# A change to a kernel

A Trainium2 kernel in raw Bass. Each change is traced through the code before it is run; then its result is given, and at the end why.

## The inputs

From the reference program:

~~~python
kernel_name = 'mk_cond_resid_d4_seqx_r4_10edf6'
~~~

The reference program's inputs, by name, type and shape:

~~~text
x: float32 [32, 64, 512]
itok_Bx257_0_4111: int32 [32, 257]
itok_B_37_3939: int32 [32]
itok_B_0_7: int32 [32]
itok_B_0_3: int32 [32]
itok_B_0_6: int32 [32]
L0_cond_Wq: float32 [512, 512]
L0_cond_Wk: float32 [256, 512]
L0_cond_Wv: float32 [256, 512]
L0_cond_Wo: float32 [512, 512]
L0_cond_q_norm_scale: float32 [64]
L0_cond_k_norm_scale: float32 [64]
L0_cond_k_blocks: float32 [4112, 4, 16, 64]
L0_cond_v_blocks: float32 [4112, 4, 16, 64]
L1_cond_weights: float32 [8, 64, 64]
L2_cond_W_base: float32 [512, 512]
L2_cond_Wt: float32 [512, 512]
L2_cond_A: float32 [4, 16, 512]
L2_cond_B_w: float32 [4, 512, 16]
L2_cond_Wp: float32 [512, 512]
L2_cond_scaling: float32 [4]
L3_cond_W: float32 [512, 512]
L3_cond_A: float32 [8, 16, 512]
L3_cond_Bm: float32 [8, 512, 16]
L3_cond_scalings: float32 [8]
~~~

## The kernel

This version passes the check below. Parts that the changes do not touch are left out, as marked.

~~~python
import concourse.bass as bass
from concourse import mybir
from contextlib import ExitStack
def paged_attention_mix_lora(nc, A):
    f32, fr = mybir.dt.float32, mybir.dt.float32r
    i32, u32 = mybir.dt.int32, mybir.dt.uint32
    ALU = mybir.AluOpType
    ACT = mybir.ActivationFunctionType
    AX = mybir.AxisListType
    NSEQ, NPAIR = 32, 16
    ROW = 516
    NROWS = 4112 * 16
    NSTEP = 128
    NB, NT = 5, 3
    BIG = 1e30
    EPS = 1e-6
    MAGIC = 12582912.0
    TWO_PI = (6.28125, 0.0019350051879882812, 3.0199159819e-07)
# ... lines 19 to 25 stand in the diff
        kn_d = nc.dram_tensor("kn_d", [2048, ROW], f32, kind="Internal").ap()
        ix_d = nc.dram_tensor("ix_d", [2, 32, 320], f32, kind="Internal").ap()
        g2_d = nc.dram_tensor("g2_d", [64, 512], f32, kind="Internal").ap()
        g3_d = nc.dram_tensor("g3_d", [128, 512], f32, kind="Internal").ap()
        e_d = nc.dram_tensor("e_d", [32, 128, 128], f32, kind="Internal").ap()
        class Area:
            def __init__(self, t, start, size):
                self.t, self.at, self.end = t, start, start + size
            def take(self, n):
                a, self.at = self.at, self.at + n
                assert self.at <= self.end, (self.at, self.end)
                return self.t[:, a:a + n]
        top, top_r = Area(M, 0, SIZE), Area(MR, 0, SIZE_R)
        def area(n, whole=top, views=2):
            a = whole.at
            whole.take(n)
            return [Area(whole.t, a, n) for _ in range(views)]
# ... lines 43 to 52 stand in the diff
        def v3(ap, a):
            return ap.rearrange("p (a b) -> p a b", a=a)
        def v4(ap, a, b):
            return ap.rearrange("p (a b c) -> p a b c", a=a, b=b)
# ... lines 57 to 71 stand in the diff
        sc23, eps = cst_a.take(2), cst_a.take(1)
        bm = cst_a.take(4)
        ones = cst_a.take(128)
        RQ = v3(cst_a.take(128), 16)
        SSQ = v3(cst_a.take(128), 16)
        G = [v3(g_b.take(1032), 2) for _ in range(NB)]
        N = [g_b.take(516) for _ in range(NT)]
        ES = M[:, g_b.at - 4096:g_b.at].rearrange("p (c k r) -> p c k r", c=32, k=4)
        TE = g_a.take(1024).rearrange("p (o e b) -> p o e b", o=16, e=2)
        TI = v3(g_a.take(96), 3)
        offt = v3(g_a.take(512), 16)
        v0, v4 = v3(g_a.take(512), 16), v3(g_a.take(512), 16)
        XA, XB = v3(g_a.take(192), 2), v3(g_a.take(192), 2)
        Xt = v3(g_a.take(176), 2)
        eq = v3(g_a.take(960), 6)
        junk = [g_a.take(96) for _ in range(6)]
# ... lines 88 to 94 left out
        s4, ridx = g_a.take(1).bitcast(i32), g_a.take(2).bitcast(u32)
# ... lines 96 to 101 left out
        WKVhl = [v3(r_a.take(2048), 4) for _ in range(2)]
        WQhl = [v3(r_a.take(2048), 4) for _ in range(2)]
        NX = 6
        xhl = [[v3(ar.take(512), 4) for _ in range(2)] for ar in (r_a, r_a, wo_b, wo_b, wo_b, wo_b)]
        xraw = [v3(x_a.take(512), 4) for _ in range(2)]
        kk = [t_a.take(256) for _ in range(2)]
        ta, tb = [t_a.take(256) for _ in range(2)], [t_a.take(256) for _ in range(2)]
        sm, sqk, sqq = t_a.take(256), t_a.take(256), t_a.take(512)
        nq = [v3(t_a.take(64), 8) for _ in range(5)]
        t_a.take(192)
        NROW = 4
        rows = [t_a.take(516) for _ in range(NROW)]
        tabk = [v3(s_a.take(128), 2) for _ in range(2)]
        small = [[s_a.take(4) for _ in range(7)] for _ in range(2)]
        t_c.take(512)
        ang = t_c.take(512)
        U, K = v3(t_c.take(1024), 2), v3(t_c.take(1024), 2)
        p_c.take(2304)
        first = [p_c.take(512) for _ in range(4)]
        wtR, wptR, w3R, wbR = (v3(qn_b.take(2048), 4) for _ in range(4))
        split = [[c_b.take(512) for _ in range(4)] for _ in range(2)]
        a2t, b2t = v3(p_a.take(256), 4), v3(p_a.take(256), 4)
        a3t, g3 = v3(p_a.take(512), 4), p_a.take(512)
# ... lines 125 to 147 stand in the diff
        tabq = v3(p_b.take(128), 2)
        taq, tbq, smq = p_b.take(512), p_b.take(512), p_b.take(512)
        Gs = ring(p_b, 2, 512)
        xn = ring(p_b, 2, 512)
        Er = ring(p_b, 2, 256)
        osv = ring(p_b, 2, 512)
        sem = {n: ctx.enter_context(nc.semaphore("done_" + n)) for n in ("T", "A", "V", "G")}
        queue = {n: [] for n in ("T", "A", "V", "G", "S")}
        place = {n: {} for n in ("T", "A", "V", "G", "S")}
        now = [0.0]
        def job(eng, name, waits, fn, at=None):
            queue[eng].append((now[0] if at is None else at, name, waits, fn))
        class Transfers:
            def __init__(self, name):
                self.sem, self.n = ctx.enter_context(nc.semaphore(name)), 0
            def go(self, eng, waits, fn, at=None):
                self.n += 16
                queue[eng].append((now[0] if at is None else at, None, waits, lambda e, s=self.sem: fn(e).then_inc(s, 16)))
                return (self, self.n)
        def in_order():
            for eng, jobs in queue.items():
                jobs.sort(key=lambda j: j[0])
                for _, name, _, _ in jobs:
# ... lines 171 to 173 left out
        def emit(eng, e):
            seen = {}
            for _, name, waits, fn in queue[eng]:
# ... lines 177 to 181 left out
                ins = fn(e)
                if name is not None:
                    ins.then_inc(sem[eng], 1)
        def load(name, dst, src, waits=(), at=None):
            return Transfers(name).go("S", list(waits), lambda e: e.dma_start(dst, src), at)
        def copy(dst, src):
            return lambda e: e.activation(dst, src, ACT.Copy)
        def sub(dst, a, b):
            return lambda e: e.tensor_tensor(dst, a, b.bitcast(f32), ALU.subtract)
# ... lines 191 to 198 left out
        def mm(e, out, l, r, start, stop):
            return e.matmul(out, l, r, start=start, stop=stop)
        plan, clock = {}, 7.2
        for name in ("F2T KV0 G2T KV1 KV2 Q0 Q1 KV3 C0 Q2 KV4 C1 KV5 C2 Q3 KV6 C3 KV7 F3T Q4 KV8 H G2 Q5 KV9 F2tr Q6 KV10 turn "
                     "E0 E1 E2 E3 KV11 Q7 KV12 Q8 KV13 Q9 KV14 KV15 Q10 Q11 Q12 Q13 Q14 KT0 KT1 Q15 end").split():
            plan[name] = clock
# ... lines 205 to 212 stand in the diff
        ld_b2 = load("ld_b2", b2t, A["b2t"], at=-7)
        ld_wpt = load("ld_wpt", wptR, A["wpt"], at=-6)
        ld_w3 = load("ld_w3", w3R, A["w3t"], at=0)
        ld_wb = load("ld_wb", wbR, A["wb"], at=0)
        ld_a3 = load("ld_a3", a3t, A["a3t"], at=0)
        ld_g3 = load("ld_g3", g3, A["g3"], at=0)
        ld_sc = load("ld_sc", sc23, A["sc23"], at=0)
        ld_seq = load("ld_seq", seq[0:1, :], A["seq"], at=0)
        xld = [Transfers(f"ld_x{i}") for i in range(2)]
        ld_x = {}
        def load_x(j):
            ld_x[j] = xld[j % 2].go("S", [("V", ("xl", j - 2))] if j >= 2 else [("G", "ones")],
                                    lambda e: e.dma_start(xraw[j % 2], A["xT"][j]), (-18.1, -15, -5)[j] if j < 3 else plan[f"KV{j}"] - 14)
        for k in range(4):
            d = load(f"ld_wkv{k}", first[k], A["wkv"][:, k, :], at=-18 + 0.1 * k)
            job("A", ("wkvh", k), [d], copy(WKVhl[0][:, k, :], first[k]), 8.3 + 0.7 * k)
            job("GGVV"[k], ("wkvl", k), [("A", ("wkvh", k))], sub(WKVhl[1][:, k, :], first[k], WKVhl[0][:, k, :]), 8.5 + 0.9 * k)
        for k in range(4):
            d = load(f"ld_wq{k}", first[k], A["wq"][:, k, :], [("GGVV"[k], ("wkvl", k))], -4)
            job("A", ("wqh", k), [d], copy(WQhl[0][:, k, :], first[k]), (17.1, 17.15, 20, 20)[k])
            job("GGVV"[k], ("wql", k), [("A", ("wqh", k))], sub(WQhl[1][:, k, :], first[k], WQhl[0][:, k, :]),
# ... lines 234 to 241 left out
        job("V", "ridx", [("V", "s4")], tt(ridx, s4.to_broadcast([128, 2]), cR, ALU.add))
        rg = Transfers("rg")
        rg.go("G", [("V", "ridx")], lambda e: e.indirect_dma_start(
            R, None, A["tabw"], bass.IndirectOffsetOnAxis(ap=ridx[:, 0:1], axis=0)))
        got_R = rg.go("G", [], lambda e: e.indirect_dma_start(
            W5[0:32, :], None, A["tabw"], bass.IndirectOffsetOnAxis(ap=ridx[0:32, 1:2], axis=0)))
# ... lines 248 to 253 left out
        job("V", "thr", [], ts(thr, kvrow, -1.0, 256.0, ALU.mult, ALU.add))
        job("V", "posf", [ld_inv], ts(posf, kvp, tcol, None, ALU.add), 3.2)
        job("V", "bit", [("V", "an")], ts(bit, an, 1.0, None, ALU.min))
        job("V", "kvm", [("V", "krm")], lambda e: e.tensor_copy(kvm, krm))
        job("V", "nbit", [("V", "bit")], ts(nbit, bit, -1.0, 1.0, ALU.mult, ALU.add))
        kvb = kvm.unsqueeze(1).to_broadcast([128, 16, 32])
        job("V", "ang", [("V", "posf")], tt(ang.rearrange("p (j f) -> p j f", j=16),
                                            posf.unsqueeze(2).to_broadcast([128, 16, 32]),
                                            inv.unsqueeze(1).to_broadcast([128, 16, 32]), ALU.mult), 3.3)
        I2P = 0.15915494309189535
        job("V", "u0", [("V", "ang")], ts(U[:, 0, :], ang, I2P, None, ALU.mult), 3.9)
        job("V", "u1", [], ts(U[:, 1, :], ang, I2P, 0.25, ALU.mult, ALU.add), 4.2)
        job("V", "k0", [("V", "u1")], ts(K, U, MAGIC, None, ALU.add), 4.5)
# ... lines 267 to 269 left out
        job("V", "r1", [("V", "k1")], stt(U, K, -TWO_PI[0], ang.unsqueeze(1).to_broadcast([128, 2, 512]),
                                          ALU.mult, ALU.add), 5.7)
# ... lines 272 to 283 left out
        job("V", "Rf", [got_R], lambda e: e.tensor_copy(Rf, R))
        job("V", "W5f", [], lambda e: e.tensor_copy(W5f[0:32, :], W5[0:32, :]))
# ... lines 286 to 298 left out
        job("V", "Wb", [("T", "wrow")], lambda e: e.tensor_copy(Wb, bank[5][:, 0:160]))
# ... lines 300 to 305 left out
        greatest.free = {}
# ... lines 307 to 318 left out
        src, dst, width = XA, XB, 96
        prev = "X1"
        for n, s in enumerate((8, 4, 2, 1)):
# ... lines 322 to 327 left out
            src, dst = dst, src
# ... lines 329 to 336 left out
        def f2t(h):
            def fn(e):
                for k in (2 * h, 2 * h + 1):
                    i = mm(e, bank[7][0:64, :], a2t[:, k, :], wtR[:, k, :], k == 0, k == 3)
                return i
# ... lines 342 to 359 left out
        for k in range(4):
            now[0] = plan[f"C{k}"] - 5
            sp = split[k % 2]
            free = [("T", ("C", k - 2))] if k >= 2 else []
# ... lines 364 to 422 left out
        e_done = tabw.go("S", [("A", ("Fe", 3))], lambda e: e.dma_start(
# ... lines 424 to 433 left out
        def split_x(j):
            s = xhl[j % NX]
            t = (8.2, 11.7, 16.5)[j] if j < 3 else plan[f"KV{j}"] - 5
            free = [("T", ("Q", j - NX))] if j >= NX else []
            job("A", ("xh", j), [ld_x[j]] + free, copy(s[0], xraw[j % 2]), t)
            job("V", ("xl", j), [("A", ("xh", j))], sub(s[1], xraw[j % 2], s[0]), t + 0.6)
        def proj(j, W, b):
            def fn(e):
                s = xhl[j % NX]
                for k in range(4):
                    for n, (p, q) in enumerate(COMBOS):
                        i = mm(e, bank[b][:, :], s[p][:, k, :], W[q][:, k, :], k == 0 and n == 0, k == 3 and n == 2)
                return i
# ... lines 447 to 450 left out
        def newton(pre, n, t, u, ss, vv, rt, r0, na, nb, rr, scale, waits, free):
            job("A", (pre + "rt", n), waits + free + [("G", "eps")], lambda e: e.activation(rt, ss, ACT.Sqrt, bias=eps, scale=1.0 / 64), t + 0.7)
            job("V", (pre + "vv", n), waits + free, ts(vv, ss, 1.0 / 64, EPS, ALU.mult, ALU.add), u)
# ... lines 454 to 457 left out
        def tile_kv(j):
# ... lines 459 to 466 left out
            free = [("V", ("Ak", j - 2)), ("G", ("Bk", j - 2))] if before else []
# ... lines 468 to 483 left out
            job("V", ("s0", j), [("G", ("Bk", j)), ("V", ("Ak", j))] + ([("V", ("rmk", j - 1))] if j else []),
                tt(s4_[:, :, 0:32], a4[:, :, 0:32], b4[:, :, 32:64], ALU.add), t + 5.1)
            job("V", ("s1", j), [], tt(s4_[:, :, 32:64], a4[:, :, 32:64], b4[:, :, 0:32], ALU.add), t + 5.3)
            job("V", ("rmk", j), [("V", ("s1", j)), ("V", ("krr", j))] + wrote,
                tt(v3(row[:, 0:256], 4), s4_, rr.unsqueeze(2).to_broadcast([128, 4, 64]), ALU.mult), t + 5.6)
            kn_done[j] = knw[j % NROW].go("S", [("V", ("rmk", j)), ("A", ("evv", j)), ("G", ("ones", NROW - 1))],
                                    lambda e: e.dma_start(kn_d[128 * j:128 * j + 128, :], row), t + 7)
        def tile_q(j):
            t = plan[f"Q{j}"]
            b = 0 if j in (11, 13, 15) else 1
            free = [("A", ("evv", 15) if j == 11 else ("evq", j - 2 if j > 11 else j - 1))] if j else []
            job("T", ("Q", j), [("G", ("wql", 1)), ("V", ("wql", 3))] + free, proj(j, WQhl, b), t)
            job("A", ("evq", j), [("T", ("Q", j))] + ([("T", "G2"), ("G", ("P3l", 3))] if j >= 8 else [("T", "G2T")]), copy(qn[:, j, :], bank[b][:, :]), t + 2.7)
            job("A", ("sqq", j), [("A", ("evq", j))] + ([("V", ("ssq", j - 1))] if j else []),
                lambda e: e.activation(sqq, qn[:, j, :], ACT.Square), t + 2.7)
            job("V", ("ssq", j), [("A", ("sqq", j))],
                lambda e: e.tensor_reduce(SSQ[:, j, :], v3(sqq, 8), AX.X, ALU.add), t + 3.8)
        def norm_q(h):
            t = plan[f"Q{8 * h + 7}"] + 4.5
            half = slice(8 * h, 8 * h + 8)
            newton("q", h, t, 1012 if h else t, SSQ[:, half], *nq, RQ[:, half], -0.0625, [("V", ("ssq", 8 * h + 7))], [("V", ("qrr", 0))] if h else [])
        def rope_q(j, t, early=None, steps=(1, 1, 2.5, 2.5)):
            free = [("V", ("q1", j - 1))] if j else pre_end
            job("G", ("tabqA", j), [("A", "sin"), ("V", "scl2")] + free, table(tabq[:, 0], j, 0, sc4, 1), early or t)
# ... lines 508 to 511 left out
            job("V", ("Aq", j), [("G", ("tabqB", j)), ("A", ("evq", j))] + free, tt(a8, q8, bc(0), ALU.mult), t + steps[0])
            job("V", ("Bq", j), [], tt(b8, q8, bc(1), ALU.mult), t + steps[1])
            job("V", ("q0", j), [("V", ("Bq", j))] + ([("V", ("rmq", j - 1))] if j else []),
                tt(s8[:, :, 0:32], a8[:, :, 0:32], b8[:, :, 32:64], ALU.add), t + steps[2])
            job("V", ("q1", j), [], tt(s8[:, :, 32:64], a8[:, :, 32:64], b8[:, :, 0:32], ALU.add), t + steps[2])
            job("V", ("rmq", j), [("V", ("q1", j)), ("V", ("qrr", j // 8))],
# ... lines 518 to 529 left out
        def turn(e):
            b = bank[7]
            for n in range(4):
                w, c = n // 2, n % 2
                e.transpose(b[:, 32 * n:32 * n + 32], Y32[0:32, w, 128 * c:128 * c + 128], ident[0:32, 0:32])
            for h in range(2):
                i = mm(e, b[64 * h:64 * h + 64, 128:160], Y32[0:32, 1, 256:320], ident[0:32, 0:32], True, True)
            return i
        now[0] = plan["turn"]
# ... lines 539 to 553 stand in the diff
        def gather_new(b):
            for c in range(2):
                patched[b] = gs[b % NB].go("G", [cached[b], *kn_all],
# ... lines 557 to 567 stand in the diff
        for k in range(4):
            buf = (stage + [G[NB - 1][:, n, 0:512] for n in range(2)])[k]
            d = load(f"ld_wo{k}", buf, A["wo"][:, k, :], [e_done], plan["KV15"] + 10)
            job("A", ("woh", k), [d, ("T", ("Q", 15))], copy(WOhl[0][:, k, :], buf), 1016 + 2.5 * k)
# ... lines 572 to 579 stand in the diff
            job("G", ("z0", n), [], lambda e, n=n: e.memset(zT[n], 0.0), plan["KV15"] + 11)
        w1ld = [Transfers(f"w1ld{i}") for i in range(2)]
        eld = [Transfers(f"eld{i}") for i in range(2)]
        gld = [Transfers(f"gld{i}") for i in range(2)]
        xnld = [Transfers(f"xnld{i}") for i in range(2)]
        outs = [Transfers(f"outs{i}") for i in range(2)]
        w1_in, e_in, g_in, xn_in, out_of = {}, {}, {}, {}, {}
        def value(e, n, hi):
            return e.value_load(seq[0:1, n:n + 1], min_val=0, max_val=hi)
        def load_pair(j):
            s = j % 2
            xn_in[j] = xnld[s].go("S", pre_end + ([("V", ("x1", j - 2))] if j >= 2 else []),
                                  lambda e: e.dma_start(xn[s], A["xn"][128 * j:128 * j + 128, :]))
            for h in range(2):
                b = 2 * j + h
                def w1(e, b=b, h=h):
                    r = value(e, b, 7)
                    return e.dma_start(BD[s][64 * h:64 * h + 64, 64 * h:64 * h + 64],
                                       A["w1"][bass.ds(r, 1), :, :].rearrange("o c d -> (o c) d"))
                w1_in[j] = w1ld[s].go("S", [ld_seq, ("G", ("bd0", 1))] + ([("G", ("BDI", j - 2))] if j >= 2 else []), w1)
            for h in range(2):
                b = 2 * j + h
                def ge(e, b=b, h=h):
                    r2, r3 = value(e, 32 + b, 3), value(e, 64 + b, 7)
                    return e.dma_start(Er[s][:, 128 * h:128 * h + 128],
                                       e_d[bass.ds(r2 * 8 + r3, 1), :, :].rearrange("o p x -> (o p) x"))
                e_in[j] = eld[s].go("S", [("G", ("El", j - 2))] if j >= 2 else [e_done], ge)
                def g2(e, b=b, h=h):
                    r2 = value(e, 32 + b, 3)
                    return e.dma_start(Gs[s][32 * h:32 * h + 16, :],
                                       g2_d[bass.ds(r2 * 16, 16), :])
                def g3l(e, b=b, h=h):
                    r3 = value(e, 64 + b, 7)
                    return e.dma_start(Gs[s][32 * h + 16:32 * h + 32, :],
                                       g3_d[bass.ds(r3 * 16, 16), :])
                gld[s].go("S", [("T", ("x4", j - 2))] if j >= 2 else [], g2)
                g_in[j] = gld[s].go("S", [], g3l)
        def add_eye(j):
            s = j % 2
            job("G", ("BDI", j), [w1_in[j]] + ([("T", ("L1", j - 2))] if j >= 2 else []),
                tt(BDI[s], BD[s], ident, ALU.add))
            er = Er[s].rearrange("p (s k r) -> p s k r", s=2, k=4)
            job("A", ("Eh", j), [e_in[j]] + ([("T", ("z", j - 2))] if j >= 2 else [("T", ("Q", 15))]), copy(Es[s][:, 0], er))
            job("G", ("El", j), [("A", ("Eh", j))], sub(Es[s][:, 1], er, Es[s][:, 0]))
        def mask(b, at=None):
# ... lines 625 to 645 stand in the diff
                for c in range(4):
# ... lines 647 to 696 stand in the diff
            j = b // 2
            def fn(e):
                for p in range(2):
                    i = e.transpose(bank[7][:, 128 * p:128 * p + 128], osb[b % 2][:, 128 * p:128 * p + 128], ident)
                return i
            job("T", ("oT", b), [("V", ("on", b))] + before, fn)
            src = bank[7][:, 0:256].rearrange("p (c t) -> p c t", c=4)
            h, l = (oT[j % 2][:, n, :, 64 * (b % 2):64 * (b % 2) + 64] for n in range(2))
            job("A", ("oTh", b), [("T", ("oT", b))] + ([("T", ("Wo", j - 2))] if j >= 2 else []), copy(h, src))
            job("V", ("oTl", b), [("A", ("oTh", b))], sub(l, src, h))
        def outproj(j, part):
            def fn(e):
                for k in (0, 1) if part == 0 else (2, 3):
                    for n, (x, y) in enumerate(COMBOS):
                        i = mm(e, bank[6][:, :], oT[j % 2][:, x, k, :], WOhl[y][:, k, :],
                               k == 0 and n == 0, k == 3 and n == 2)
                return i
            name = ("Woa", j) if part == 0 else ("Wo", j)
            waits = [("V", ("oTl", 2 * j + 1)), ("V", ("wol", 3))] + ([("A", ("out", j - 1))] if j else [("V", "Hb"), ("A", "F2s")])
            job("T", name, waits if part == 0 else [], fn)
            if part:
                job("V", ("x1", j), [("T", ("Wo", j)), xn_in[j]] + ([("T", ("L1", j - 1))] if j else []),
                    tt(x1, bank[6][:, :], xn[j % 2], ALU.add))
        def mixtok(j, before):
            def fn(e):
                for c in range(4):
                    i = mm(e, bank[7][:, 128 * c:128 * c + 128], x1[:, 128 * c:128 * c + 128], BDI[j % 2], True, True)
                return i
            job("T", ("L1", j), [("V", ("x1", j)), ("G", ("BDI", j))] + before, fn)
            src = v3(bank[7][:, :], 4)
            job("A", ("x2h", j), [("T", ("L1", j))] + ([("T", ("x4b", j - 1))] if j else []), copy(x2T[0], src))
            job("V", ("x2l", j), [("A", ("x2h", j))], sub(x2T[1], src, x2T[0]))
        def lowrank(j):
            s = j % 2
            def fn(e):
                for h in range(2):
                    for k in range(4):
                        for n, (x, y) in enumerate(COMBOS):
                            i = mm(e, bank[7][0:32, 64 * h:64 + 64 * h], Es[s][:, x, h, k, :],
                                   x2T[y][:, k, 64 * h:64 * h + 64], k == 0 and n == 0, k == 3 and n == 2)
                return i
            job("T", ("z", j), [("V", ("x2l", j)), ("G", ("El", j))], fn)
            for h in range(2):
                job("A", (f"zc{h}", j), [("T", ("z", j)), ("G", ("z0", 1))] + ([("T", ("x4", j - 2))] if j >= 2 else []),
                    copy(zT[s][32 * h:32 * h + 32, 64 * h:64 * h + 64], bank[7][0:32, 64 * h:64 * h + 64]))
        def final(j, part):
            s = j % 2
            def fn(e):
                if part < 2:
                    for k in (0, 1) if part == 0 else (2, 3):
                        for n, (x, y) in enumerate(COMBOS):
                            i = mm(e, bank[6][:, :], x2T[x][:, k, :], Chl[y][:, k, :], k == 0 and n == 0, False)
                else:
                    i = mm(e, bank[6][:, :], zT[s][0:64, :], Gs[s][0:64, :], False, True)
                return i
            name = (("x4a", j), ("x4b", j), ("x4", j))[part]
            waits = ([("V", ("x2l", j)), ("V", ("Cl", 3))], [], [("A", ("zc1", j)), g_in[j]])[part]
            job("T", name, waits, fn)
            if part == 2:
                job("A", ("out", j), [("T", ("x4", j))] + ([out_of[j - 2]] if j >= 2 else [("V", ("wol", 3))]),
                    copy(osv[s], bank[6][:, :]))
                out_of[j] = outs[s].go("S", [("A", ("out", j))],
                                       lambda e: e.dma_start(A["out"][128 * j:128 * j + 128, :], osv[s]))
        for b in range(3):
            mask(b, plan["KV15"] + 1 + 2 * b)
        now[0] = plan["KV15"] + 10
        gather_new(0)
# ... lines 764 to 772 stand in the diff
        load_pair(0)
        load_pair(1)
        keysT(0, 0, plan["KT0"])
        keysT(0, 1, plan["KT1"])
        queriesT(0, [("V", "idxN")], plan["end"])
        keysT(1, 0, 1006)
        keysT(1, 1, 1008)
        for i in range(-2, NSTEP + 14):
# ... lines 781 to 783 left out
            if g == 0 and 1 <= b <= NSEQ:
                normed(b - 1)
            if i + 2 < NSTEP:
                scores(i + 2)
            if 0 <= i + 1 < NSTEP:
                probsT(i + 1)
            if i + 2 < NSTEP:
                softmax(i + 2)
            if i >= 0:
                jp = j - 1
                if k == 1 and 0 <= jp < NPAIR:
                    headsT(2 * jp + 1, [("V", ("oTl", 2 * jp))])
                if g == 0 and 1 <= b and b + 1 < NSEQ:
                    keysT(b + 1, 0)
                if g == 1 and 1 <= b and b + 1 < NSEQ:
                    keysT(b + 1, 1)
                if k == 0 and 0 <= jp - 1 < NPAIR:
                    final(jp - 1, 2)
                    if jp + 1 < NPAIR:
                        load_pair(jp + 1)
                if k == 1 and 0 <= jp < NPAIR:
                    add_eye(jp)
# ... lines 806 to 812 stand in the diff
                    mixtok(jp, [("V", ("oTl", 2 * jp + 1))])
                if k == 5 and 0 <= jp < NPAIR:
                    lowrank(jp)
                if k == 6 and 0 <= jp < NPAIR:
                    final(jp, 0)
# ... lines 818 to 824 stand in the diff
                    if b >= 1 and b + 2 < NSEQ:
                        mask(b + 2)
                    if 1 <= b and b + NB - 1 < NSEQ:
# ... lines 828 to 837 stand in the diff
            @block.sync
            def _(e):
                emit("S", e)
                for t, n in closing:
                    e.wait_ge(t.sem, n)
            @block.tensor
            def _(e):
                emit("T", e)
            @block.scalar
            def _(e):
                emit("A", e)
            @block.vector
            def _(e):
                emit("V", e)
            @block.gpsimd
            def _(e):
                emit("G", e)
    return place, queue
_INV = [0x3f800000, 0x3f3ff911, 0x3f0ff59a, 0x3ed7e89b, 0x3ea1e89b, 0x3e72d423, 0x3e361887, 0x3e088d77,
        0x3dcccccd, 0x3d99940d, 0x3d6655c2, 0x3d2cba15, 0x3d0186e3, 0x3cc2434f, 0x3c91ad39, 0x3c5a7bf2,
# ... lines 858 to 871 stand in the diff
def _layout(np, x, tables, lens, subj, a2, a3, p):
    def rows(w):
        return np.ascontiguousarray(w.reshape(4, 128, -1).transpose(1, 0, 2))
    def heads(w):
        return w.reshape(2, 2, 2, 64, 512).transpose(0, 2, 1, 3, 4).reshape(512, 512)
    c, r = _constants(np)
    i32 = np.int32
    ii = np.concatenate([np.tile(lens, 4)[:, None], np.broadcast_to(r, (128, 2)), np.tile([[8, 4, 2, 1]], (128, 1)),
                         np.tile(lens[None, :], (128, 1)), np.repeat(lens.reshape(16, 2).T, 64, axis=0),
                         np.zeros((128, 1))], 1).astype(i32)
    padded = np.pad(tables, ((0, 0), (16, 8)))
    n = 4112 * 16
    cache = np.ones((n, 516), np.float32)
    cache[:, 0:256] = p["k_blocks"].transpose(0, 2, 1, 3).reshape(n, 256)
    cache[:, 256:].reshape(n, 4, 65)[:, :, 0:64] = p["v_blocks"].transpose(0, 2, 1, 3).reshape(n, 4, 64)
    sc = np.zeros((128, 2), np.float32)
    sc[:64, 0], sc[:, 1] = np.repeat(p["scaling"], 16), np.repeat(p["scalings"], 16)
    return {
        "ii": ii, "cst": c, "scl": np.concatenate([p["q_norm_scale"], p["k_norm_scale"]])[None, :],
        "seq": np.concatenate([subj, a2, a3]).astype(i32)[None, :],
        "tabw": np.stack([padded[:, n:n + 276] for n in range(6)], 2).reshape(-1, 6),
        "cache": cache,
        "xT": np.ascontiguousarray(x.reshape(16, 128, 4, 128).transpose(0, 3, 2, 1)),
        "xn": x.reshape(2048, 512),
        "wkv": rows(np.concatenate([p["Wk"], p["Wv"]]).T), "wq": rows(heads(p["Wq"]).T),
        "wo": rows(heads(np.ascontiguousarray(p["Wo"].T))),
# ... lines 898 to 900 left out
        "g3": np.ascontiguousarray(p["Bm"].transpose(0, 2, 1)).reshape(128, 512), "sc23": sc,
    }
def kernel(x, itok_Bx257_0_4111, itok_B_37_3939, itok_B_0_7, itok_B_0_3, itok_B_0_6, **rest):
    import numpy as np
# ... lines 905 to 907 left out
    for k, v in rest.items():
        name = k.split("_cond_")[1]
        p[{"A": "A2" if k.startswith("L2") else "A3"}.get(name, name)] = np.asarray(v)
    arrays = _layout(np, np.asarray(x), np.asarray(itok_Bx257_0_4111), np.asarray(itok_B_37_3939),
                     np.asarray(itok_B_0_7), np.asarray(itok_B_0_3), np.asarray(itok_B_0_6), p)
# ... lines 913 to 916 left out
    aps["out"] = nc.dram_tensor("out", (2048, 512), mybir.dt.float32, kind="ExternalOutput").ap()
    paged_attention_mix_lora(nc, aps)
    r = run_bass_kernel_spmd(nc, [{"in_" + n: np.ascontiguousarray(a) for n, a in arrays.items()}], core_ids=[0])
    return r.results[0]["out"].reshape(32, 64, 512)
~~~

## The check

Each version is built for the chip and then run in the instruction-level simulator with its race detector on. The run must end, and the outputs must be finite and agree with the reference within bounds. A version can fail by a data race, a semaphore race, a deadlock, NaN or inf, wrong values, a read of memory that it has not written, or a refusal by the build. The simulator fills memory that was never written with NaN and refuses most reads of bytes that still belong to an earlier tile. The race detector takes semaphore waits and drains, with what follows from them, as order. Queue order serves between TensorE's matmuls and transposes, except in the row-tile case below; on another engine it does not order a compute instruction's write after an earlier compute instruction's read, whatever the distance. It also counts as data races, when nothing orders them, two engines on one PSUM bank and 32-partition quadrant, reads included; two matmuls from different row tiles of one tiling mode into one bank and quadrant; and two Pool instructions in which different Q7 cores both read or both write the same 16 partitions, the cores being counted from each operand's start partition. A wait on an engine's compute instruction covers its earlier compute instructions. Most reads of SBUF or PSUM bytes last written under another tensor's name are refused, padding included.

## Change 1, to the kernel above

~~~diff
--- before.py
+++ after.py
@@ -19,7 +19,7 @@
     COMBOS = ((0, 0), (0, 1), (1, 0))
     ctx = ExitStack()
     with ctx:
-        SIZE, SIZE_R = 30344, 18432
+        SIZE, SIZE_R = 29964, 18432
         M = ctx.enter_context(nc.sbuf_tensor("M", [128, SIZE], f32))
         MR = ctx.enter_context(nc.sbuf_tensor("MR", [128, SIZE_R], fr))
         bank = [ctx.enter_context(nc.psum_tensor(f"bank{i}", [128, 512], f32)) for i in range(8)]
@@ -43,10 +43,10 @@
         qn_a, qn_b = area(8192)
         cst_a, _ = area(2760)
         g_a, g_b = area(NB * 1032 + NT * 516)
-        x_a, x_b = area(1024)
+        x_a, x_b = area(1152)
         t_a, t_b, t_c = area(5136, views=3)
         s_a, s_b = area(768)
-        p_a, p_b, p_c = area(5600, views=3)
+        p_a, p_b, p_c = area(5248, views=3)
         c_a, c_b = area(4096, top_r)
         wo_a, wo_b = area(4096, top_r)
         r_a, r_b = area(4096 + 4096 + 2048, top_r)
@@ -57,15 +57,15 @@
         qn = v3(qn_a.take(8192), 16)
         Chl = [v3(c_a.take(2048), 4) for _ in range(2)]
         WOhl = [v3(wo_a.take(2048), 4) for _ in range(2)]
-        cst = cst_a.take(492)
-        ident, ub = cst[:, 0:128], cst[:, 128:448]
-        inv, tcol, sgn = cst[:, 448:480], cst[:, 480:481], cst[:, 484:488]
-        blk = cst[0:64, 488:492]
+        cst = cst_a.take(556)
+        ident, ub = cst[:, 0:128], cst[:, 128:512]
+        inv, tcol, sgn = cst[:, 512:544], cst[:, 544:545], cst[:, 548:552]
+        blk = cst[0:64, 552:556]
         cs = cst_a.take(1024).rearrange("p (c j f) -> p c j f", c=2, j=16)
         sclA, sclB = cst_a.take(128), cst_a.take(128)
         idxC = v3(cst_a.take(64).bitcast(u32), 2)
         idxW = v3(cst_a.take(64).bitcast(u32), 2)
-        idxN = cst_a.take(16).bitcast(u32)
+        idxN = cst_a.take(32).bitcast(u32)
         thr = cst_a.take(32)
         seq = cst_a.take(96).bitcast(i32)
         ii = cst_a.take(56).bitcast(i32)
@@ -125,23 +125,23 @@
         F2T, G2T = p_a.take(512), v3(p_a.take(256), 4)
         Hb, F2s = v3(p_a.take(512), 4), p_a.take(256)
         F3T, Gt = p_a.take(512), p_a.take(512)
-        p_a.take(480)
+        p_a.take(128)
         stage = [p_a.take(512) for _ in range(2)]
         F2v = F2s.rearrange("p (k e r) -> p k e r", k=4, e=4)
         def ring(ar, n, size, f=lambda ap: ap):
             return [f(ar.take(size)) for _ in range(n)]
-        KT = ring(r_b, 2, 1280, lambda ap: ap.rearrange("p (h g s) -> p h g s", h=2, g=2))
+        KT = ring(r_b, 2, 1280, lambda ap: ap.rearrange("p (g s) -> p g s", g=4))
         oT = ring(r_b, 2, 1024, lambda ap: ap.rearrange("p (h c t) -> p h c t", h=2, c=4))
-        qT = ring(r_b, 2, 1024, lambda ap: ap.rearrange("p (h b c t) -> p h b c t", h=2, b=2, c=4))
+        qT = ring(r_b, 2, 1536, lambda ap: ap.rearrange("p (h b c t) -> p h b c t", h=3, b=2, c=4))
         x2T = [v3(r_b.take(512), 4) for _ in range(2)]
         Es = ring(r_b, 2, 512, lambda ap: ap.rearrange("p (h s k r) -> p h s k r", h=2, s=2, k=4))
-        PTs = ring(t_b, 3, 384)
-        P = ring(t_b, 3, 384)
+        PTs = ring(t_b, 2, 640)
+        P = t_b.take(1280)
         rec, mn, _ = t_b.take(8), t_b.take(8), t_b.take(240)
         osb = ring(t_b, 2, 256)
         Sm = ring(t_b, 3, 320)
         x1 = t_b.take(512)
-        Mb = ring(x_b, 3, 320)
+        Mb = ring(x_b, 3, 384)
         zT = ring(s_b, 2, 128)
         BD = ring(s_b, 2, 128)
         BDI = ring(s_b, 2, 128)
@@ -205,8 +205,8 @@
             clock += {"F2T": 5.4, "G2T": 1.7, "F3T": 3.4, "G2": 3.4, "H": 0.9, "F2tr": 0.3, "turn": 0.4, "KT0": 0.6, "KT1": 0.6}.get(
                 name, 1.7 if name[0] == "E" else 2.6)
         ld_ii = load("ld_ii", ii, A["ii"], at=-20)
-        ld_inv = load("ld_inv", cst[:, 448:492], A["cst"][:, 448:492], at=-18.5)
-        ld_cst = load("ld_cst", cst[:, 0:448], A["cst"][:, 0:448], at=-18.15)
+        ld_inv = load("ld_inv", cst[:, 512:556], A["cst"][:, 512:556], at=-18.5)
+        ld_cst = load("ld_cst", cst[:, 0:512], A["cst"][:, 0:512], at=-18.15)
         ld_scl = load("ld_scl", sclA, A["scl"].partition_broadcast(128), at=-8)
         ld_a2 = load("ld_a2", a2t, A["a2t"], at=-18.3)
         ld_wt = [load(f"ld_wt{n}", wtR[:, 2 * n:2 * n + 2, :], A["wt"][:, 2 * n:2 * n + 2, :], at=-18.2) for n in range(2)]
@@ -539,15 +539,14 @@
         job("T", "turn", [back, ("V", "gt2")], turn)
         job("V", "idxC", [("T", "turn")], lambda e: e.tensor_copy(idxC, v3(bank[7][:, 0:64], 2)))
         job("V", "idxW", [], lambda e: e.tensor_copy(idxW, v3(bank[7][:, 64:128], 2)))
-        job("V", "idxN0", [], lambda e: e.tensor_copy(idxN[0:64, :], bank[7][0:64, 128:160:2]))
-        job("V", "idxN", [], lambda e: e.tensor_copy(idxN[64:128, :], bank[7][64:128, 129:160:2]))
+        job("V", "idxN", [], lambda e: e.tensor_copy(idxN, bank[7][:, 128:160]))
         kn_all = [kn_done[j] for j in range(16 - NROW, 16)]
         gs = [Transfers(f"gather{i}") for i in range(NB)]
         tsem = [Transfers(f"tail{i}") for i in range(NT)]
         cached, patched, tailed = {}, {}, {}
         def gather_cache(b):
             for c in range(2):
-                cached[b] = gs[b % NB].go("G", ([("V", "idxN"), ("T", "turn")] if b < 2 else [e_done] + [("V", ("wol", 3))] * (b == NB - 1)) + ([("T", ("PV", 4 * (b - NB) + 3))] if b >= NB else []),
+                cached[b] = gs[b % NB].go("G", ([("V", "idxN"), ("T", "turn")] if b < 2 else [e_done] + [("V", ("wol", 3))] * (b == NB - 1)) + ([("T", ("PV", 2 * (b - NB) + 1))] if b >= NB else []),
                                           lambda e, c=c: e.indirect_dma_start(
                     G[b % NB][:, c, :], None, A["cache"], bass.IndirectOffsetOnAxis(ap=idxC[:, c, b:b + 1], axis=0),
                     bounds_check=NROWS - 1, oob_is_err=False))
@@ -557,11 +556,16 @@
                                            lambda e, c=c: e.indirect_dma_start(
                     G[b % NB][:, c, :], None, kn_d, bass.IndirectOffsetOnAxis(ap=idxW[:, c, b:b + 1], axis=0),
                     bounds_check=2047, oob_is_err=False))
-        def gather_tail(j):
-            tailed[j] = tsem[j % NT].go("G", [e_done, *kn_all] + ([("T", ("PV", 8 * (j - NT) + 7))] if j >= NT else []),
+        def gather_tail(b, at=None):
+            n = N[b % NT]
+            tailed[b] = tsem[b % NT].go("G", [e_done, *kn_all] + ([("T", ("PV", 2 * (b - NT) + 1))] if b >= NT else []),
                                         lambda e: e.indirect_dma_start(
-                N[j % NT], None, kn_d, bass.IndirectOffsetOnAxis(ap=idxN[:, j:j + 1], axis=0),
+                n, None, kn_d, bass.IndirectOffsetOnAxis(ap=idxN[:, b:b + 1], axis=0),
                 bounds_check=2047, oob_is_err=False))
+        def zero_tail(b, at=None):
+            v = N[b % NT][:, 256:516].rearrange("p (c e d) -> p c e d", c=2, e=2)
+            job("V", ("zero0", b), [tailed[b]], lambda e: e.memset(v[0:64, :, 1, :], 0.0), at)
+            job("V", ("zero", b), [], lambda e: e.memset(v[64:128, :, 0, :], 0.0), at)
         for b in range(NB):
             now[0] = (plan["turn"] + 2, plan["turn"] + 6, plan["KV15"] + 5.5, 1000, 1026)[b]
             gather_cache(b)
@@ -572,8 +576,6 @@
             job("V", ("wol", k), [("A", ("woh", k))], sub(WOhl[1][:, k, :], buf, WOhl[0][:, k, :]), 1017 + 2.5 * k)
         now[0] = plan["KV15"] + 9.5
         end1 = [("V", ("rmk", 15)), *kn_all]
-        for n in range(3):
-            job("G", ("pad", n), end1 + [("V", ("ssq", 15))], lambda e, n=n: e.memset(P[n][:, 320:384], 0.0), 1003)
         for n in range(2):
             job("G", ("bd0", n), end1, lambda e, n=n: e.memset(BD[n], 0.0), plan["KV15"] + 11)
         for n in range(2):
@@ -625,21 +627,25 @@
             job("G", ("mask", b), [("V", ("min", 4 * (b - 3) + 3))] if b >= 3 else [("V", ("xl", 15))],
                 ts(Mb[b % 3], ub, thr[:, b:b + 1], BIG, ALU.is_lt, ALU.mult), at)
         def keysT(b, gp, at=None):
-            sl, j, r = b % NB, b // 2, 64 * (b % 2)
+            sl = b % NB
             n = 2 * b + gp
             o = bank[5 if n == 1 else 4]
             def fn(e):
                 c0 = 128 * gp
                 for c in range(2):
-                    e.transpose(o[:, 128 * c:128 * c + 128], G[sl][:, c, c0:c0 + 128], ident)
-                return e.transpose(o[:, 256:320], N[j % NT][r:r + 64, c0:c0 + 128], ident[r:r + 64, r:r + 64])
+                    e.transpose(o[:, 64 + 128 * c:192 + 128 * c], G[sl][:, c, c0:c0 + 128], ident)
+                for c in (0, 320):
+                    i = e.transpose(o[:, c:c + 64], N[b % NT][0:64, c0:c0 + 128], ident[0:64, 0:64])
+                return i
             free = [("A", ("Ee", 2)), ("A", ("Ee", 3))][n:n + 1] or [
-                ("V", ("qTl", n // 4)) if n >= 4 and n % 4 == 0 else ("V", ("KTl", n - 1))]
-            job("T", ("KT", n), [patched[b], tailed[j]] + free, fn, at)
-            h, l = KT[b % 2][:, 0, gp, :], KT[b % 2][:, 1, gp, :]
-            job("A", ("KTh", n), [("T", ("KT", n))] + ([("T", ("S", 4 * b - 5))] if b >= 2 else []),
-                copy(h, o[:, 0:320]), at and at + 0.6)
-            job("V", ("KTl", n), [("A", ("KTh", n))], sub(l, o[:, 0:320], h), at and at + 1)
+                ("V", ("qTl1", n // 4)) if n >= 4 and n % 4 == 0 else ("V", ("KTl1", n - 1))]
+            job("T", ("KT", n), [patched[b], tailed[b]] + free, fn, at)
+            for h in range(2):
+                k, s = KT[b % 2][:, 2 * gp + h, :], o[64 * h:64 * h + 64, 64 - 64 * h:384 - 64 * h]
+                hi, lo = k[64 * h:64 * h + 64], k[64 - 64 * h:128 - 64 * h]
+                job("A", (f"KTh{h}", n), [("T", ("KT", n))] + ([("T", ("S", 4 * b - 5))] if b >= 2 else []),
+                    copy(hi, s), at and at + 0.6)
+                job("V", (f"KTl{h}", n), [("A", (f"KTh{h}", n))], sub(lo, s, hi), at and at + 1)
         def queriesT(j, before, at=None):
             o = bank[4 if j else 7]
             def fn(e):
@@ -647,50 +653,62 @@
                     i = e.transpose(o[:, 128 * c:128 * c + 128], qn[:, j, 128 * c:128 * c + 128], ident)
                 return i
             job("T", ("qT", j), [("V", ("rmq", j))] + before, fn, at)
-            src = o[:, :].rearrange("p (c b t) -> p c b t", c=4, b=2)
-            h, l = (qT[j % 2][:, n].rearrange("p b c t -> p c b t") for n in range(2))
-            job("A", ("qTh", j), [("T", ("qT", j))] + ([("T", ("S", 8 * j - 9))] if j >= 2 else []), copy(h, src), at and at + 0.05)
-            job("V", ("qTl", j), [("A", ("qTh", j))], sub(l, src, h), at and at + 0.1)
+            src = o[:, :].rearrange("p (c b t) -> p b c t", c=4, b=2)
+            free = [("T", ("S", 8 * j - 9))] if j >= 2 else []
+            for n in range(2):
+                r, x = slice(64 * n, 64 * n + 64), slice(64 - 64 * n, 128 - 64 * n)
+                q = qT[j % 2]
+                job("A", (f"qTh{n}", j), [("T", ("qT", j))] + free, copy(q[r, n], src[r]), at and at + 0.05)
+                job("A", (f"qTx{n}", j), [], copy(q[x, n], src[r]), at and at + 0.06)
+                job("V", (f"qTl{n}", j), [("A", (f"qTh{n}", j))], sub(q[r, 2], src[r], q[r, n]), at and at + 0.1)
         def scores(i):
             b, g = i // 4, i % 4
-            j, gp, r = b // 2, g // 2, 64 * (g % 2)
-            def fn(e):
-                for n, (x, y) in enumerate(COMBOS):
-                    q = qT[j % 2][r:r + 64, x, b % 2, 2 * gp:2 * gp + 2, :].rearrange("p c t -> p (c t)")
-                    m = mm(e, bank[i % 2][:, 0:320], q, KT[b % 2][r:r + 64, y, gp, :], n == 0, n == 2)
-                return m
-            job("T", ("S", i), [("V", ("KTl", 2 * b + gp)), ("V", ("qTl", j))] +
+            j, gp, h = b // 2, g // 2, g % 2
+            r = slice(64 * h, 64 * h + 64)
+            odd = 64 - 64 * h
+            def fn(e):
+                q = [qT[j % 2][:, x, b % 2, 2 * gp:2 * gp + 2, :].rearrange("p c t -> p (c t)") for x in (h, 2)]
+                k = KT[b % 2][:, g, :]
+                mm(e, bank[i % 2][:, 0:320], q[0], k, True, False)
+                return mm(e, bank[i % 2][:, 0:320], q[1][r], k[r], False, True)
+            job("T", ("S", i), [("V", ("KTl1", 2 * b + gp)), ("V", ("qTl1", j)), ("A", ("qTx1", j))] +
                 ([("V", ("min", i - 2))] if i >= 2 else [("A", ("evq", 15)), ("A", ("evv", 15))]), fn)
             job("V", ("min", i), [("T", ("S", i)), ("G", ("mask", b))] + [("A", ("exp", i - 3)) if i >= 3 else ("V", ("ssq", 15))],
-                lambda e: e.tensor_tensor_reduce(Sm[i % 3], bank[i % 2][:, 0:320], Mb[b % 3], 1.0, 3e38, ALU.add, ALU.min,
-                                                 mn[:, i % 8:i % 8 + 1]))
+                lambda e: e.tensor_tensor_reduce(Sm[i % 3], bank[i % 2][:, 0:320], Mb[b % 3][:, odd:odd + 320], 1.0, 3e38,
+                                                 ALU.add, ALU.min, mn[:, i % 8:i % 8 + 1]))
         def softmax(i):
-            job("A", ("exp", i), [("V", ("min", i))] + ([("T", ("PT", i - 3))] if i >= 3 else [("T", ("Q", 15))]),
-                lambda e: e.activation(P[i % 3][:, 0:320], Sm[i % 3], ACT.Exp, bias=mn[:, i % 8:i % 8 + 1], scale=-1.0))
+            s = 320 * (i % 4)
+            job("A", ("exp", i), [("V", ("min", i))] + ([("T", ("PT", i - 4 | 1))] if i >= 4 else [("T", ("Q", 15))]),
+                lambda e: e.activation(P[:, s:s + 320], Sm[i % 3], ACT.Exp, bias=mn[:, i % 8:i % 8 + 1], scale=-1.0))
         def probsT(i):
-            odd = (i // 4) % 2
-            def fn(e):
-                o, p = bank[2 + i % 2], P[i % 3]
-                e.transpose(o[:, 0:128], p[:, 0:128], ident)
-                e.transpose(o[:, 128:256], p[:, 128:256], ident)
-                at = 192 if odd else 256
-                return e.transpose(o[:, 256:384], p[:, at:at + 128], ident)
-            job("T", ("PT", i), [("A", ("exp", i)), ("G", ("pad", 2))] + ([("A", ("PTe", i - 2))] if i >= 2 else [("A", ("Ee", 1))]), fn)
-            job("A", ("PTe", i), [("T", ("PT", i))] + ([("T", ("PV", i - 3))] if i >= 3 else []),
-                copy(PTs[i % 3], bank[2 + i % 2][:, 0:384]))
-        def values(i):
-            b, g = i // 4, i % 4
-            sl, j, r = b % NB, b // 2, 64 * (b % 2)
-            def fn(e):
-                o, p, c0 = bank[5][:, 65 * g:65 * g + 65], PTs[i % 3], 256 + 65 * g
-                for c in range(2):
-                    mm(e, o, p[:, 128 * c:128 * c + 128], G[sl][:, c, c0:c0 + 65], c == 0, False)
-                return mm(e, o, p[r:r + 64, 256:384], N[j % NT][r:r + 64, c0:c0 + 65], False, True)
-            job("T", ("PV", i), [("A", ("PTe", i))] + ([("V", ("on", b - 1))] if b else [("V", ("KTl", 1))]), fn)
+            h, u = i % 2, i // 2
+            s = 640 * (u % 2)
+            o = bank[2 + h]
+            n = 384 if h else 256
+            def fn(e):
+                for c, x in enumerate((384, 512, 256) if h else (0, 128)):
+                    m = e.transpose(o[:, 128 * c:128 * c + 128], P[:, s + x:s + x + 128], ident)
+                return m
+            job("T", ("PT", i), [("A", ("exp", i))] + ([("A", ("PTe", i - 2))] if i >= 2 else [("A", ("Ee", 1))]), fn)
+            job("A", ("PTe", i), [("T", ("PT", i))] + ([("T", ("PV", u - 2))] if u >= 2 else []),
+                copy(PTs[u % 2][:, 256 * h:256 * h + n], o[:, 0:n]))
+        def values(u):
+            b, gp = u // 2, u % 2
+            sl = b % NB
+            def fn(e):
+                p, c0 = PTs[u % 2], 256 + 130 * gp
+                o = bank[5][:, 130 * gp:130 * gp + 130]
+                mm(e, o, p[:, 512:640], N[b % NT][:, c0:c0 + 130], True, False)
+                for h in range(2):
+                    for c in range(2):
+                        m = mm(e, o[:, 65 * h:65 * h + 65], p[:, 256 * h + 128 * c:256 * h + 128 * c + 128],
+                               G[sl][:, c, c0 + 65 * h:c0 + 65 * h + 65], False, c == 1)
+                return m
+            job("T", ("PV", u), [("A", ("PTe", 2 * u + 1)), ("V", ("zero", b))] + ([("V", ("on", b - 1))] if b else [("V", ("KTl1", 1))]), fn)
         def normed(b):
             o = bank[5][:, 0:260].rearrange("p (g d) -> p g d", g=4)
             rc = rec[:, 4 * (b % 2):4 * (b % 2) + 4]
-            job("V", ("rec", b), [("T", ("PV", 4 * b + 3))] + ([("V", ("on", b - 2))] if b >= 2 else [("V", ("qrr", 1))]), lambda e: e.reciprocal(rc, o[:, :, 64]))
+            job("V", ("rec", b), [("T", ("PV", 2 * b + 1))] + ([("V", ("on", b - 2))] if b >= 2 else [("V", ("qrr", 1))]), lambda e: e.reciprocal(rc, o[:, :, 64]))
             job("V", ("on", b), [("V", ("rec", b))] + ([("T", ("oT", b - 2))] if b >= 2 else []),
                 tt(v3(osb[b % 2], 4), o[:, :, 0:64], rc.unsqueeze(2).to_broadcast([128, 4, 64]), ALU.mult))
         def headsT(b, before):
@@ -764,9 +782,12 @@
         gather_tail(0)
         gather_new(1)
         now[0] = 1000
+        gather_tail(1)
         gather_new(2)
-        gather_tail(1)
+        gather_tail(2)
         gather_new(3)
+        for b in range(3):
+            zero_tail(b, (1001, 1003, 1013)[b])
         now[0] = 1027
         gather_new(4)
         now[0] = 1000
@@ -806,7 +827,7 @@
                 if k == 2 and 0 <= jp < NPAIR:
                     outproj(jp, 0)
                 if k == 2 and j + 1 < NPAIR:
-                    queriesT(j + 1, [("V", ("KTl", 4 * j + 3))])
+                    queriesT(j + 1, [("V", ("KTl1", 4 * j + 3))])
                 if k == 3 and 0 <= jp < NPAIR:
                     outproj(jp, 1)
                 if k == 4 and 0 <= jp < NPAIR:
@@ -818,7 +839,7 @@
                 if k == 7 and 0 <= jp < NPAIR:
                     final(jp, 1)
                 if k == 7 and j < NPAIR:
-                    headsT(2 * j, [("A", ("zc1", jp))] if jp >= 0 else [("V", ("qTl", 0))])
+                    headsT(2 * j, [("A", ("zc1", jp))] if jp >= 0 else [("V", ("qTl1", 0))])
                 if k == 6 and j + EARLY < NPAIR:
                     rope_q(j + EARLY, now[0], None, (0.5, 1, 3, 10.5))
                 if g == 0 and b < NSEQ:
@@ -828,10 +849,13 @@
                         gather_cache(b + NB - 1)
                     if 2 <= b and b + NB - 2 < NSEQ:
                         gather_new(b + NB - 2)
-                    if b % 2 == 0 and 2 <= b and b // 2 + 1 < NPAIR:
-                        gather_tail(b // 2 + 1)
-            if 0 <= i < NSTEP:
-                values(i)
+                if 1 <= b and b + 2 < NSEQ:
+                    if g == 0:
+                        gather_tail(b + 2)
+                    if g == 3:
+                        zero_tail(b + 2)
+            if 0 <= i < NSTEP and g % 2:
+                values(i // 2)
         closing = [(t, t.n) for t in (bounce, tabw, *knw, *outs)]
         in_order()
         with nc.Block() as block:
@@ -858,14 +882,14 @@
         0x3c23d70a, 0x3bf5b9b0, 0x3bb8449c, 0x3b8a2e77, 0x3b4f3e38, 0x3b1b690d, 0x3ae91528, 0x3aaec98e,
         0x3a83126f, 0x3a44948c, 0x3a136a16, 0x39dd1725, 0x39a5cb60, 0x3978a815, 0x393a7753, 0x390bd472]
 def _constants(np):
-    c = np.zeros((128, 492), np.float32)
+    c = np.zeros((128, 556), np.float32)
     c[:, 0:128] = np.eye(128)
-    t, u = np.arange(128)[:, None] % 64, np.arange(320)[None, :]
-    c[:, 128:448] = np.where((u > t) & (u <= t + 256), u, -1e9)
-    c[:, 448:480] = np.array(_INV, np.uint32).view(np.float32)
-    c[:, 480] = np.arange(128) % 64
-    c[:, 484:488] = [1, -1, 1, -1]
-    c[:64, 488:492] = np.arange(64)[:, None] // 16 == np.arange(4)[None, :]
+    t, u = np.arange(128)[:, None] % 64, np.arange(-64, 320)[None, :] % 320
+    c[:, 128:512] = np.where((u > t) & (u <= t + 256), u, -1e9)
+    c[:, 512:544] = np.array(_INV, np.uint32).view(np.float32)
+    c[:, 544] = np.arange(128) % 64
+    c[:, 548:552] = [1, -1, 1, -1]
+    c[:64, 552:556] = np.arange(64)[:, None] // 16 == np.arange(4)[None, :]
     p = np.arange(128)
     r = np.stack([(p % 32) * 276 + 5 * (p // 32), (p % 32) * 276 + 16], 1)
     return c, r
~~~

### Trace

1. Hunks in order.
 - SIZE falls to 29964. x_a grows to 1152 and p_a shrinks to 5248.
 - cst widens to 556 (ub 384 columns) and idxN to 32.
 - The p_a filler is 128, so stage moves.
 - KT becomes `(g s)` and qT has three planes of 512.
 - PTs becomes two slots of 640, P one run of 1280, Mb three of 384. Everything after them in t_b moves.
 - Constant loads are re-cut.
 - idxN is one copy. gather_cache waits on `PV 2*(b-NB)+1`.
 - gather_tail is per sequence, and zero_tail is new on V.
 - The pad memsets go.
 - keysT, queriesT, scores, softmax, probsT, values and normed are rewritten for head pairs (banks 0 to 5, 7).
 - Prologue and main-loop calls follow, then `_constants`.

2. Space. M: 8192+2760+6708+1152+5136+768+5248 = 29964, exactly SIZE. p_a: 4096+128+1024 = 5248. p_b: 128+1536+1024+1024+512+1024 = 5248. r_b: 2560+2048+3072+1024+1024 = 9728 of 10240. Visible cst takes total 2571 of 2760. M and MR together take 193584 bytes per partition, below the usable 208 KiB. No overflow.

3. Does the moved stage collide? It now covers p 4224..5248. `first` (p_c) covers 2304..4352, so stage[0] overlaps first[3]. Its load waits on `e_done`, which follows A `Fe 3`. T's Q0 waits on V `wql 3`, the last reader of first[3], and E3 comes after Q0 on T. The wait of Fe 3 itself is left out, but it evidently follows E3. In p_b, stage equals osv, and the first `out` copies wait on `wol 3`. Closed.

4. Mb[2] covers x 768..1152, over xraw[1]. Masks 0 to 2 wait on `("V", ("xl", 15))`, behind every read of xraw. Closed.

5. Score layout. For h=1, `o[64:128, 0:320]` is tail then cache. For h=0, `o[0:64, 64:384]` is cache then tail. Mb is `arange(-64,320) % 320`: offset 64 gives 0..319, and offset 0 gives 256..319 then 0..255. They agree. In scores, rows r of KT hold hi and the other 64 hold lo, while q plane h holds hi in both halves; the second matmul adds q lo times k hi on rows r. Three products, as COMBOS requires.

6. P layout, pair u: s = 640*(u%2). Even i fills s..s+320 and odd i s+320..s+640. Columns 256..384 hold both tails, transposed by odd i as chunk `256` into PTs 512..640. Chunks 384 and 512 land at PTs 256..512. values uses 512:640 against 130 columns of N with start=True, then accumulates 65 columns per head. zero_tail clears head 1 in rows 0..63 and head 0 in rows 64..127. As the Trainium skill says, a first matmul clears bits over the whole bank, not data; group gp=0 is finished by then. The columns agree.

7. Slot reuse. exp 4 waits on `PT (4-4)|1` = PT 1, the last reader of P 0..640; PTe 4 waits on PV 0. Middle: exp 62 waits on PT 59, the last reader of that half. Last: exp 127 waits on PT 123. Tail b=3 in N[0] waits on PV 1, and its memsets on tailed 3; keysT reads columns 0..255 while the memsets write 256 and up. No pad columns are read any more.

8. The t area must be laid out, since t_b moved over the prologue's buffers. t_a: kk 0..512, ta and tb ..1536, sm ..1792, sqk ..2048, sqq 2048..2560, nq[0] 2560..2624, nq[1..4] ..2880, filler ..3072, rows 3072..5136. The total is exactly 5136, so no unseen take lies between. t_b after: PTs 0..1280, P 1280..2560, rec 2560..2568, mn 2568..2576, filler ..2816, osb 2816..3328, Sm 3328..4288, x1 4288..4800. Before: P ended at 2304, so rec and mn lay at 2304..2320, inside sqq.

9. So mn moved from sqq onto nq[0]. Do its waits still cover it? `min` carries `[("A", ("exp", i - 3)) if i >= 3 else ("V", ("ssq", 15))]`. ssq 15 is the last reader of sqq, right for the old place. nq[0] is the `vv` buffer of `newton("q", h, ..., SSQ[:, half], *nq, ...)`. For h=1, V `qvv 1` is queued at `u = 1012`, writes all 64 columns 2560..2624, and waits only on `ssq 15` and `qrr 0`. Neither names an exp or a min.

10. Which comes first on V? The line setting now[0] in the main loop is left out. The visible schedule has now[0] = 1000 before the loop, keysT(1, ...) at 1006 and 1008, and zero_tail at 1001 for the first pair's values; i = -2 already issues min 0. The newton part was put at 1012 on purpose instead of right after Q15, which suggests the first score steps start ahead of it. Also `rec 0` (i=4) waits on `qrr 1`, so newton must end before i=4; 1012 thus probably falls among the first six steps.

11. Case A, some min before qvv 1: min n writes mn[:, n], then qvv 1 overwrites 2568..2576. exp n on ScalarE reads `bias=mn[:, n]`. Min n's own waits name exp n-3 at most, and the newest exp is likely unordered against the write of qvv 1: a write by V against a read by A. The bias may also be lost. Later mins may in turn overwrite vv before the newton lines read it.

12. Case B, every min after the newton chain: its later steps read each other's results, so V's waits would likely cover the read of vv, and min 0 would be safe. Those lines are left out. This case needs i = -2 later than about 1013, which the 1001 to 1008 entries make unlikely.

13. The other overlays. rec and osb: rec b<2 waits on `qrr 1`, and `on` on rec. Sm over rows 0 to 2 and x1 over rows 2 and 3: S waits on KTl1, which follows gathers waiting on kn_all. P over sqq: exp follows min, hence ssq 15. r_b: qT and x2T over WQhl follow Q15 through T's order. All closed.

14. Weighing. The arithmetic of the new layout holds. The one access left open is mn inside nq[0], whose wait still names ssq 15 while qvv 1 writes there at 1012. The forecast is a data race between that VectorE write and the ScalarE exp read of mn; wrong values would come behind it. The doubt is the hidden start time of the loop.

Verdict before the run: it fails with a data race (chance of passing: 24 in 100).

### Result

The version failed with a data race.

~~~text
PsumBankConflict: PSUM bank conflict (core 0): DVE READ(bank7) and the earlier Activation READ(bank7) both use PSUM bank 7, partitions 0-31, and nothing orders them: the earlier instruction is Activation instruction #151 and engine DVE is only synchronized with Activation instructions through #149.
Prior Instruction I-6046 : ACT Activation out=[dt.float32r@MR_set+1192448:[[18432, 64], [1, 512]]] in=[dt.float32@bank7_set:[[512, 64], [64, 2], [128, 4], [1, 64]], 0, 1, 0] func=ActivationFunctionType.Copy  update:S[done_A]++1
Current Instruction I-7709 : DVE TensorTensor wait:S[done_A]>=149 out=[dt.float32r@MR_set+13824:[[18432, 64], [1, 512]]] in=[dt.float32@bank7_set:[[512, 64], [64, 2], [128, 4], [1, 64]], dt.float32@MR_set+12800:[[18432, 64], [1, 512]]] op=AluOpType.subtract  update:S[done_V]++1
~~~

## Why change 1 failed

Another version passed the same check. Against the failing version:

~~~diff
--- before.py
+++ after.py
@@ -19,7 +19,7 @@
     COMBOS = ((0, 0), (0, 1), (1, 0))
     ctx = ExitStack()
     with ctx:
-        SIZE, SIZE_R = 29964, 18432
+        SIZE, SIZE_R = 30096, 18432
         M = ctx.enter_context(nc.sbuf_tensor("M", [128, SIZE], f32))
         MR = ctx.enter_context(nc.sbuf_tensor("MR", [128, SIZE_R], fr))
         bank = [ctx.enter_context(nc.psum_tensor(f"bank{i}", [128, 512], f32)) for i in range(8)]
@@ -41,7 +41,7 @@
             whole.take(n)
             return [Area(whole.t, a, n) for _ in range(views)]
         qn_a, qn_b = area(8192)
-        cst_a, _ = area(2760)
+        cst_a, _ = area(2892)
         g_a, g_b = area(NB * 1032 + NT * 516)
         x_a, x_b = area(1152)
         t_a, t_b, t_c = area(5136, views=3)
@@ -74,6 +74,7 @@
         ones = cst_a.take(128)
         RQ = v3(cst_a.take(128), 16)
         SSQ = v3(cst_a.take(128), 16)
+        nq = [v3(cst_a.take(64), 8) for _ in range(5)]
         G = [v3(g_b.take(1032), 2) for _ in range(NB)]
         N = [g_b.take(516) for _ in range(NT)]
         ES = M[:, g_b.at - 4096:g_b.at].rearrange("p (c k r) -> p c k r", c=32, k=4)
@@ -107,8 +108,7 @@
         kk = [t_a.take(256) for _ in range(2)]
         ta, tb = [t_a.take(256) for _ in range(2)], [t_a.take(256) for _ in range(2)]
         sm, sqk, sqq = t_a.take(256), t_a.take(256), t_a.take(512)
-        nq = [v3(t_a.take(64), 8) for _ in range(5)]
-        t_a.take(192)
+        t_a.take(512)
         NROW = 4
         rows = [t_a.take(516) for _ in range(NROW)]
         tabk = [v3(s_a.take(128), 2) for _ in range(2)]
@@ -660,7 +660,7 @@
                 q = qT[j % 2]
                 job("A", (f"qTh{n}", j), [("T", ("qT", j))] + free, copy(q[r, n], src[r]), at and at + 0.05)
                 job("A", (f"qTx{n}", j), [], copy(q[x, n], src[r]), at and at + 0.06)
-                job("V", (f"qTl{n}", j), [("A", (f"qTh{n}", j))], sub(q[r, 2], src[r], q[r, n]), at and at + 0.1)
+                job("V", (f"qTl{n}", j), [("A", (f"qTx{n}", j))], sub(q[r, 2], src[r], q[r, n]), at and at + 0.1)
         def scores(i):
             b, g = i // 4, i % 4
             j, gp, h = b // 2, g // 2, g % 2
@@ -702,7 +702,7 @@
                 for h in range(2):
                     for c in range(2):
                         m = mm(e, o[:, 65 * h:65 * h + 65], p[:, 256 * h + 128 * c:256 * h + 128 * c + 128],
-                               G[sl][:, c, c0 + 65 * h:c0 + 65 * h + 65], False, c == 1)
+                               G[sl][:, c, c0 + 65 * h:c0 + 65 * h + 65], False, h + c == 2)
                 return m
             job("T", ("PV", u), [("A", ("PTe", 2 * u + 1)), ("V", ("zero", b))] + ([("V", ("on", b - 1))] if b else [("V", ("KTl1", 1))]), fn)
         def normed(b):
~~~

`queriesT` now has ScalarE read each partition half of its bank (bank 7 for j=0, bank 4 after that) twice: `qTh{n}` and then `qTx{n}` both copy `src[r]`. The VectorE `qTl{n}` reads the same `src[r]` but waits only on `("A", (f"qTh{n}", j))`. For j=0 the copies are queued at `at + 0.05` and `at + 0.06`, so ScalarE's order is qTh0, qTh1, qTx0, qTx1. The VectorE wait is done_A>=149, which fits qTh0. I-6046 is #151, which fits qTx0: 1192448 = 64·18432 + 12800, partition 64 of plane 0. I-7709 writes 13824 = 12800 + 1024, plane 2, so it is `qTl0`. Both read bank 7 on partitions 0 to 63, unordered.

The old code had one ScalarE read, and the sub waited on it. The repair waits on `("A", (f"qTx{n}", j))`; a wait on an engine's compute instruction covers its earlier compute instructions, so qTh is covered too, and that is a cure.

The rule is in the check, and the Trainium skill's PSUM page measures it on trn2: a ScalarE read with a VectorE read on one bank and quadrant raises `PSUM_COLLISION` and spoils the readers' data. This version could meet the same error and wrong data on a chip if the two reads overlap in time (not run).

The trace in hindsight. The outcome was reached by a wrong cause: the forecast race was `mn` over nq[0], while the message names bank 7 in `queriesT`. Step 5 uses what the new `qTx` copies write, but no step set their reads of bank 7 against `qTl`'s wait. Step 14 is false: "The one access left open is mn inside nq[0]"; `qTl0` against `qTx0` was open too. The other recounted numbers hold, among them 29964, 193584, 9728 and mn at 2568..2576.

Steps 10 to 12 rest on the left-out start time in the main loop, so the `mn` race is likely but not run, and the result does not settle it. The passing version lacks it: `nq` comes from `cst_a` and the old columns are `t_a.take(512)` filler.

To carry over. When a change adds a second ScalarE read of a PSUM region, check that any VectorE reader of the same bank and quadrant is ordered against both of those reads, for instance by a wait on the last of them, because two reads conflict there as well.
